# DVE's ordering against the Activation engine on the shared transpose and layer-0 PSUM banks, in a raw-semaphore three-layer CIN and MLP kernel

A Trainium2 kernel in raw Bass, reviewed for correctness before it was run.

## The reference

~~~python
import numpy as np
import jax
import jax.numpy as jnp
def _softmax(x, axis=-1):
    return jax.nn.softmax(x, axis=axis)
def _gelu(x):
    return jax.nn.gelu(x, approximate=True)
def _silu(x):
    return jax.nn.silu(x)
def _sigmoid(x):
    return jax.nn.sigmoid(x)
def _layernorm(x, axis=-1, eps=1e-05):
    m = jnp.mean(x, axis=axis, keepdims=True)
    v = jnp.var(x, axis=axis, keepdims=True)
    return (x - m) / jnp.sqrt(v + eps)
def _scatter_add(tgt, idx, src, axis=0):
    return tgt.at[idx].add(src)
def _segment_sum(src, seg, n):
    return jax.ops.segment_sum(src, seg, n)
kernel_name = 'mk_dlrm_tower_d1_rec_r8_c8d416'
def setup_inputs(seed: int=0):
    np.random.seed(seed)
    _w = jnp.asarray
    def _rec_inputs():
        import jax
        import jax.numpy as jnp
        _tk = jax.random.key(seed)
        dense_ctx = jax.random.normal(jax.random.fold_in(_tk, 190), (512, 16), jnp.float32)
        ids = jnp.stack([jax.random.randint(jax.random.fold_in(_tk, 200 + f), (512,), 0, v, jnp.int32) for f, v in enumerate([1000, 1250, 125000, 1250, 1000, 1250, 1250, 125000, 1250, 125000, 125000, 125000, 12500, 1000, 125000, 125000, 12500, 1000, 1250, 125000, 1250, 125000, 12500, 1250, 12500, 125000, 1000, 1000, 1250, 1000, 1250, 12500, 1000, 1250, 1000, 125000, 1000, 1000, 125000])], axis=1)
        tbl_0 = 0.05 * jax.random.normal(jax.random.fold_in(_tk, 500 + 0), (1000, 16), jnp.float32)
        tbl_1 = 0.05 * jax.random.normal(jax.random.fold_in(_tk, 500 + 1), (1250, 16), jnp.float32)
        tbl_2 = 0.05 * jax.random.normal(jax.random.fold_in(_tk, 500 + 2), (125000, 16), jnp.float32)
        tbl_3 = 0.05 * jax.random.normal(jax.random.fold_in(_tk, 500 + 3), (1250, 16), jnp.float32)
        tbl_4 = 0.05 * jax.random.normal(jax.random.fold_in(_tk, 500 + 4), (1000, 16), jnp.float32)
        tbl_5 = 0.05 * jax.random.normal(jax.random.fold_in(_tk, 500 + 5), (1250, 16), jnp.float32)
        tbl_6 = 0.05 * jax.random.normal(jax.random.fold_in(_tk, 500 + 6), (1250, 16), jnp.float32)
        tbl_7 = 0.05 * jax.random.normal(jax.random.fold_in(_tk, 500 + 7), (125000, 16), jnp.float32)
        tbl_8 = 0.05 * jax.random.normal(jax.random.fold_in(_tk, 500 + 8), (1250, 16), jnp.float32)
        tbl_9 = 0.05 * jax.random.normal(jax.random.fold_in(_tk, 500 + 9), (125000, 16), jnp.float32)
        tbl_10 = 0.05 * jax.random.normal(jax.random.fold_in(_tk, 500 + 10), (125000, 16), jnp.float32)
        tbl_11 = 0.05 * jax.random.normal(jax.random.fold_in(_tk, 500 + 11), (125000, 16), jnp.float32)
        tbl_12 = 0.05 * jax.random.normal(jax.random.fold_in(_tk, 500 + 12), (12500, 16), jnp.float32)
        tbl_13 = 0.05 * jax.random.normal(jax.random.fold_in(_tk, 500 + 13), (1000, 16), jnp.float32)
        tbl_14 = 0.05 * jax.random.normal(jax.random.fold_in(_tk, 500 + 14), (125000, 16), jnp.float32)
        tbl_15 = 0.05 * jax.random.normal(jax.random.fold_in(_tk, 500 + 15), (125000, 16), jnp.float32)
        tbl_16 = 0.05 * jax.random.normal(jax.random.fold_in(_tk, 500 + 16), (12500, 16), jnp.float32)
        tbl_17 = 0.05 * jax.random.normal(jax.random.fold_in(_tk, 500 + 17), (1000, 16), jnp.float32)
        tbl_18 = 0.05 * jax.random.normal(jax.random.fold_in(_tk, 500 + 18), (1250, 16), jnp.float32)
        tbl_19 = 0.05 * jax.random.normal(jax.random.fold_in(_tk, 500 + 19), (125000, 16), jnp.float32)
        tbl_20 = 0.05 * jax.random.normal(jax.random.fold_in(_tk, 500 + 20), (1250, 16), jnp.float32)
        tbl_21 = 0.05 * jax.random.normal(jax.random.fold_in(_tk, 500 + 21), (125000, 16), jnp.float32)
        tbl_22 = 0.05 * jax.random.normal(jax.random.fold_in(_tk, 500 + 22), (12500, 16), jnp.float32)
        tbl_23 = 0.05 * jax.random.normal(jax.random.fold_in(_tk, 500 + 23), (1250, 16), jnp.float32)
        tbl_24 = 0.05 * jax.random.normal(jax.random.fold_in(_tk, 500 + 24), (12500, 16), jnp.float32)
        tbl_25 = 0.05 * jax.random.normal(jax.random.fold_in(_tk, 500 + 25), (125000, 16), jnp.float32)
        tbl_26 = 0.05 * jax.random.normal(jax.random.fold_in(_tk, 500 + 26), (1000, 16), jnp.float32)
        tbl_27 = 0.05 * jax.random.normal(jax.random.fold_in(_tk, 500 + 27), (1000, 16), jnp.float32)
        tbl_28 = 0.05 * jax.random.normal(jax.random.fold_in(_tk, 500 + 28), (1250, 16), jnp.float32)
        tbl_29 = 0.05 * jax.random.normal(jax.random.fold_in(_tk, 500 + 29), (1000, 16), jnp.float32)
        tbl_30 = 0.05 * jax.random.normal(jax.random.fold_in(_tk, 500 + 30), (1250, 16), jnp.float32)
        tbl_31 = 0.05 * jax.random.normal(jax.random.fold_in(_tk, 500 + 31), (12500, 16), jnp.float32)
        tbl_32 = 0.05 * jax.random.normal(jax.random.fold_in(_tk, 500 + 32), (1000, 16), jnp.float32)
        tbl_33 = 0.05 * jax.random.normal(jax.random.fold_in(_tk, 500 + 33), (1250, 16), jnp.float32)
        tbl_34 = 0.05 * jax.random.normal(jax.random.fold_in(_tk, 500 + 34), (1000, 16), jnp.float32)
        tbl_35 = 0.05 * jax.random.normal(jax.random.fold_in(_tk, 500 + 35), (125000, 16), jnp.float32)
        tbl_36 = 0.05 * jax.random.normal(jax.random.fold_in(_tk, 500 + 36), (1000, 16), jnp.float32)
        tbl_37 = 0.05 * jax.random.normal(jax.random.fold_in(_tk, 500 + 37), (1000, 16), jnp.float32)
        tbl_38 = 0.05 * jax.random.normal(jax.random.fold_in(_tk, 500 + 38), (125000, 16), jnp.float32)
        _rk = jax.random.fold_in(_tk, 7)
        W_top1 = 0.05 * jax.random.normal(jax.random.fold_in(_tk, 801), (400, 512), jnp.float32)
        W_top2 = 0.0441942 * jax.random.normal(jax.random.fold_in(_tk, 802), (512, 256), jnp.float32)
        W_top3 = 0.0625 * jax.random.normal(jax.random.fold_in(_tk, 803), (256, 1), jnp.float32)
        b_top1 = jnp.zeros((512,), jnp.float32)
        b_top2 = jnp.zeros((256,), jnp.float32)
        return (dense_ctx, ids, tbl_0, tbl_1, tbl_2, tbl_3, tbl_4, tbl_5, tbl_6, tbl_7, tbl_8, tbl_9, tbl_10, tbl_11, tbl_12, tbl_13, tbl_14, tbl_15, tbl_16, tbl_17, tbl_18, tbl_19, tbl_20, tbl_21, tbl_22, tbl_23, tbl_24, tbl_25, tbl_26, tbl_27, tbl_28, tbl_29, tbl_30, tbl_31, tbl_32, tbl_33, tbl_34, tbl_35, tbl_36, tbl_37, tbl_38, W_top1, b_top1, W_top2, b_top2, W_top3)
    dense_ctx, ids, tbl_0, tbl_1, tbl_2, tbl_3, tbl_4, tbl_5, tbl_6, tbl_7, tbl_8, tbl_9, tbl_10, tbl_11, tbl_12, tbl_13, tbl_14, tbl_15, tbl_16, tbl_17, tbl_18, tbl_19, tbl_20, tbl_21, tbl_22, tbl_23, tbl_24, tbl_25, tbl_26, tbl_27, tbl_28, tbl_29, tbl_30, tbl_31, tbl_32, tbl_33, tbl_34, tbl_35, tbl_36, tbl_37, tbl_38, W_top1, b_top1, W_top2, b_top2, W_top3 = _rec_inputs()
    def _L0_rec_setup():
        import jax, jax.numpy as jnp
        import numpy as np
        B, F0, D = (512, 39, 16)
        CIN = [128, 128, 128]
        def _cin_layer(X0, Xi, W, b):
            H = W.shape[0]
            F0_, Fi = (X0.shape[1], Xi.shape[1])
            Wr = W.reshape(H, F0_, Fi)
            return jnp.einsum('hjk,bjd,bkd->bhd', Wr, X0, Xi) + b[None, :, None]
        key = jax.random.key(seed)
        ks = jax.random.split(key, 4)
        x = jax.random.normal(ks[0], (B, F0, D), dtype=jnp.float32)
        fields = [F0] + CIN
        inp = {'embedded_features': x}
        for i in range(len(CIN)):
            cin = F0 * fields[i]
            cout = fields[i + 1]
            kw = jax.random.fold_in(ks[1], i)
            inp[f'W{i}'] = jax.random.normal(kw, (cout, cin), dtype=jnp.float32) / np.sqrt(cin)
            inp[f'b{i}'] = jnp.zeros((cout,), dtype=jnp.float32)
        return inp
    _L0_rec_all = _L0_rec_setup()
    _L0_rec_in = {k: v for k, v in _L0_rec_all.items() if k in ('W0', 'b0', 'W1', 'b1', 'W2', 'b2')}
    del _L0_rec_all
    return {'dense_ctx': dense_ctx, 'ids': ids, 'tbl_0': tbl_0, 'tbl_1': tbl_1, 'tbl_2': tbl_2, 'tbl_3': tbl_3, 'tbl_4': tbl_4, 'tbl_5': tbl_5, 'tbl_6': tbl_6, 'tbl_7': tbl_7, 'tbl_8': tbl_8, 'tbl_9': tbl_9, 'tbl_10': tbl_10, 'tbl_11': tbl_11, 'tbl_12': tbl_12, 'tbl_13': tbl_13, 'tbl_14': tbl_14, 'tbl_15': tbl_15, 'tbl_16': tbl_16, 'tbl_17': tbl_17, 'tbl_18': tbl_18, 'tbl_19': tbl_19, 'tbl_20': tbl_20, 'tbl_21': tbl_21, 'tbl_22': tbl_22, 'tbl_23': tbl_23, 'tbl_24': tbl_24, 'tbl_25': tbl_25, 'tbl_26': tbl_26, 'tbl_27': tbl_27, 'tbl_28': tbl_28, 'tbl_29': tbl_29, 'tbl_30': tbl_30, 'tbl_31': tbl_31, 'tbl_32': tbl_32, 'tbl_33': tbl_33, 'tbl_34': tbl_34, 'tbl_35': tbl_35, 'tbl_36': tbl_36, 'tbl_37': tbl_37, 'tbl_38': tbl_38, 'W_top1': W_top1, 'b_top1': b_top1, 'W_top2': W_top2, 'b_top2': b_top2, 'W_top3': W_top3, 'L0_rec_W0': _L0_rec_in['W0'], 'L0_rec_b0': _L0_rec_in['b0'], 'L0_rec_W1': _L0_rec_in['W1'], 'L0_rec_b1': _L0_rec_in['b1'], 'L0_rec_W2': _L0_rec_in['W2'], 'L0_rec_b2': _L0_rec_in['b2']}
def reference(dense_ctx, ids, tbl_0, tbl_1, tbl_2, tbl_3, tbl_4, tbl_5, tbl_6, tbl_7, tbl_8, tbl_9, tbl_10, tbl_11, tbl_12, tbl_13, tbl_14, tbl_15, tbl_16, tbl_17, tbl_18, tbl_19, tbl_20, tbl_21, tbl_22, tbl_23, tbl_24, tbl_25, tbl_26, tbl_27, tbl_28, tbl_29, tbl_30, tbl_31, tbl_32, tbl_33, tbl_34, tbl_35, tbl_36, tbl_37, tbl_38, W_top1, b_top1, W_top2, b_top2, W_top3, L0_rec_W0, L0_rec_b0, L0_rec_W1, L0_rec_b1, L0_rec_W2, L0_rec_b2):
    import jax
    import jax.numpy as jnp
    def _L0_rec_ref(embedded_features, W0, b0, W1, b1, W2, b2):
        import jax, jax.numpy as jnp
        import numpy as np
        B, F0, D = (512, 39, 16)
        CIN = [128, 128, 128]
        def _cin_layer(X0, Xi, W, b):
            H = W.shape[0]
            F0_, Fi = (X0.shape[1], Xi.shape[1])
            Wr = W.reshape(H, F0_, Fi)
            return jnp.einsum('hjk,bjd,bkd->bhd', Wr, X0, Xi) + b[None, :, None]
        X0 = embedded_features
        Ws = [(W0, b0), (W1, b1), (W2, b2)]
        Xi = X0
        res = []
        for W, b in Ws:
            Xi = _cin_layer(X0, Xi, W, b)
            res.append(Xi.sum(axis=2))
        return jnp.concatenate(res, axis=1)
    e = jnp.stack([tbl_0[ids[:, 0]], tbl_1[ids[:, 1]], tbl_2[ids[:, 2]], tbl_3[ids[:, 3]], tbl_4[ids[:, 4]], tbl_5[ids[:, 5]], tbl_6[ids[:, 6]], tbl_7[ids[:, 7]], tbl_8[ids[:, 8]], tbl_9[ids[:, 9]], tbl_10[ids[:, 10]], tbl_11[ids[:, 11]], tbl_12[ids[:, 12]], tbl_13[ids[:, 13]], tbl_14[ids[:, 14]], tbl_15[ids[:, 15]], tbl_16[ids[:, 16]], tbl_17[ids[:, 17]], tbl_18[ids[:, 18]], tbl_19[ids[:, 19]], tbl_20[ids[:, 20]], tbl_21[ids[:, 21]], tbl_22[ids[:, 22]], tbl_23[ids[:, 23]], tbl_24[ids[:, 24]], tbl_25[ids[:, 25]], tbl_26[ids[:, 26]], tbl_27[ids[:, 27]], tbl_28[ids[:, 28]], tbl_29[ids[:, 29]], tbl_30[ids[:, 30]], tbl_31[ids[:, 31]], tbl_32[ids[:, 32]], tbl_33[ids[:, 33]], tbl_34[ids[:, 34]], tbl_35[ids[:, 35]], tbl_36[ids[:, 36]], tbl_37[ids[:, 37]], tbl_38[ids[:, 38]]], axis=1)
    z = _L0_rec_ref(e, L0_rec_W0, L0_rec_b0, L0_rec_W1, L0_rec_b1, L0_rec_W2, L0_rec_b2)
    z = z.reshape(z.shape[0], -1)
    h = jnp.concatenate([z, dense_ctx], axis=1)
    h = jnp.maximum(h @ W_top1 + b_top1, 0.0)
    h = jnp.maximum(h @ W_top2 + b_top2, 0.0)
    y = h @ W_top3
    return y
_drawn_inputs = setup_inputs
def setup_inputs(seed=0):
    import zlib
    import numpy as np
    out = dict(_drawn_inputs(seed))
    spreads = {'b_top1': (0.0, 0.1),
     'b_top2': (0.0, 0.1),
     'L0_rec_b0': (0.0, 0.1),
     'L0_rec_b1': (0.0, 0.1),
     'L0_rec_b2': (0.0, 0.1)}
    factors = {'tbl_0': 8.0,
     'tbl_1': 5.827,
     'tbl_2': 5.312,
     'tbl_3': 7.027,
     'tbl_4': 8.0,
     'tbl_5': 8.0,
     'tbl_6': 8.0,
     'tbl_7': 6.841,
     'tbl_8': 8.0,
     'tbl_9': 8.0,
     'tbl_10': 8.0,
     'tbl_11': 6.657,
     'tbl_12': 8.0,
     'tbl_13': 8.0,
     'tbl_14': 4.509,
     'tbl_15': 5.831,
     'tbl_16': 8.0,
     'tbl_17': 8.0,
     'tbl_18': 8.0,
     'tbl_19': 5.936,
     'tbl_20': 7.137,
     'tbl_21': 8.0,
     'tbl_22': 8.0,
     'tbl_23': 8.0,
     'tbl_24': 8.0,
     'tbl_25': 7.452,
     'tbl_26': 5.842,
     'tbl_27': 8.0,
     'tbl_28': 8.0,
     'tbl_29': 8.0,
     'tbl_30': 6.984,
     'tbl_31': 6.623,
     'tbl_32': 8.0,
     'tbl_33': 6.797,
     'tbl_34': 8.0,
     'tbl_35': 7.382,
     'tbl_36': 8.0,
     'tbl_37': 6.762,
     'tbl_38': 8.0,
     'L0_rec_W0': 3.32}
    for name, (base, spread) in spreads.items():
        noise = np.random.default_rng([zlib.crc32(name.encode()), seed]).standard_normal(out[name].shape)
        drawn = base * np.exp(spread * noise) if base else spread * noise
        out[name] = jnp.asarray(drawn.astype(out[name].dtype))
    for name, factor in factors.items():
        out[name] = (out[name] * factor).astype(out[name].dtype)
    return out
~~~

## The kernel before

This version failed with a data race:

~~~text
PsumBankConflict: PSUM bank conflict (core 0): Activation READ(ps_tr) and the earlier DVE READ(ps_tr) both use PSUM bank 6, partitions 0-31, and nothing orders them: the earlier instruction is DVE instruction #54 and engine Activation is only synchronized with DVE instructions through #53. Two engines may not access one 2048-byte PSUM bank within the same 32-partition quadrant at the same time, reads included and whether or not their bytes overlap (here partitions 0-127 on DVE and 0-127 on Activation): the bank is one single-ported RAM per partition and the hardware does not arbitrate. On trn2 the NEFF runs to completion and NRT reports TRAINIUM_NC_ERROR_TYPE_PSUM_COLLISION (NRT_EXEC_COMPLETED_WITH_ERR, code 1004), a colliding read can return corrupted data and a colliding Activation or DVE write is mostly dropped; measured for every pairing of a PE write, an Activation read or write and a DVE read or write in one block, clean across quadrants and across banks. Order the two with a semaphore wait, or put them on different banks. (neuron-cc's scheduler fences such pairs, in a pass concourse does not run; Tile serializes the accesses to each PSUM bank.)
Prior Instruction I-3157 : DVE TensorTensor wait:S[xt_turned]>=1 out=[dt.float32@bd_set:[[2560, 128], [320, 4], [1, 312]]] in=[dt.float32@ps_tr_set:[[512, 128], [40, 4], [1, 39], [0, 8]], dt.float32@mask_set:[[8, 128], [0, 4], [0, 39], [1, 8]]] op=AluOpType.mult  update:S[bd_made]++1
[cut]
~~~

~~~python
from contextlib import ExitStack
import concourse.bass as bass
from concourse import mybir
ALU = mybir.AluOpType
ACT = mybir.ActivationFunctionType
AX_X = mybir.AxisListType.X
F32 = mybir.dt.float32
F32R = mybir.dt.float32r
I32 = mybir.dt.int32
P = 128
B = 512
F = 39
D = 16
H = 128
TB = P // D
BLOCKS = B // P
TILES = P // TB
QT = 4
QUADS = TILES // QT
QN = QT * P
SHIFTS = (F + 1) // 2
SPC = 3
CHUNKS = -(-SHIFTS // SPC)
REP = SPC * F
SETS = 4
PER_SET = D // SETS
SIZES = [4] * 9 + [3]
FIRST = [sum(SIZES[:g]) for g in range(len(SIZES))]
GROUPS = len(SIZES)
YBANKS = 5
KIND = "ADAADADAAD"
DVE_GROUPS = [g for g in range(GROUPS) if KIND[g] == "D"]
ACT_GROUPS = [g for g in range(GROUPS) if KIND[g] == "A"]
POOLED = 4
DVE_STEPS = sum(SIZES[g] for g in DVE_GROUPS)
DVE_DONE = {g: sum(SIZES[x] for x in DVE_GROUPS if x <= g) for g in DVE_GROUPS}
ACT_STEPS = len(ACT_GROUPS)
POOL_STEPS = POOLED - 1
JOIN_STEPS = ACT_STEPS - POOLED + 4
GATHERS = [list(range(F))[4 * t:4 * t + 4] for t in range(TILES)]
PREP_W1 = GROUPS
PREP_W2 = GROUPS
PREP_W0 = 2
PREP = PREP_W1 + PREP_W2 + PREP_W0 + 1
def chunk_rows(c):
    return F * min(SPC, SHIFTS - SPC * c)
def build(nc, dense_ctx, ids, tables, W_top1, b_top1, W_top2, b_top2, W_top3, W0, b0, W1, b1, W2, b2, out):
    K1 = W_top1.shape[0]
    M1 = W_top1.shape[1]
    M2 = W_top2.shape[1]
    C = dense_ctx.shape[1]
    MC1, MC2 = M1 // P, M2 // P
    w2t_dram = nc.dram_tensor("w2t_dram", (P, F * H), F32, kind="Internal").ap()
    dense_t_dram = nc.dram_tensor("dense_t_dram", (C, B), F32, kind="Internal").ap()
    with ExitStack() as ctx:
        def sb(name, shape, dt=F32):
            return ctx.enter_context(nc.sbuf_tensor(name, shape, dt))
        def sem(name):
            return ctx.enter_context(nc.semaphore(name))
        ps_y = ctx.enter_context(nc.psum_tensor("ps_y", [P, YBANKS, 512], F32))
        ps_x1 = ctx.enter_context(nc.psum_tensor("ps_x1", [P, 512], F32))
        ps_tr = ctx.enter_context(nc.psum_tensor("ps_tr", [P, 512], F32))
        ps_g = ctx.enter_context(nc.psum_tensor("ps_g", [P, 512], F32))
        w1_hi = sb("w1_hi", [P, F * H], F32R)
        w1_lo = sb("w1_lo", [P, F * H], F32R)
        w0t = sb("w0t", [P, CHUNKS, H])
        g_all = sb("g_all", [P, F + 1, B])
        x0 = sb("x0", [P, TILES * P])
        bz = sb("bz", [P, 2, CHUNKS, QN])
        emb = sb("emb", [P, SPC, F, D])
        ids_cur = sb("ids_cur", [P, F], I32)
        ident = sb("ident", [P, P])
        mask = sb("mask", [P, TB])
        x1_hi = sb("x1_hi", [P, 2, QN], F32R)
        x1_lo = sb("x1_lo", [P, 2, QN], F32R)
        xt = sb("xt", [P, 2, QT, F])
        bd = sb("bd", [P, 2, QT, F + 1, TB])
        prod = sb("prod", [P, ACT_STEPS, 4 * H])
        part = sb("part", [P, 2, 4 * H])
        acc = sb("acc", [P, 2, 2, H])
        x2 = sb("x2", [P, 2, H])
        r1 = sb("r1", [P, B])
        r3 = w0t[:].rearrange("p c h -> p (c h)")[:, 0:B]
        dense_sb = sb("dense_sb", [P, BLOCKS, C])
        b1_row = sb("b1_row", [P, H])
        b0_col = sb("b0_col", [P, 1])
        b2_col = sb("b2_col", [P, 1])
        b02_sum = sb("b02_sum", [P, 2])
        bt1 = sb("bt1", [P, MC1])
        bt2 = sb("bt2", [P, MC2])
        wt3 = sb("wt3", [P, MC2])
        y_row = part[:, 0, :]
        flat_g = g_all[:].rearrange("p j b -> p (j b)")
        w1_in = flat_g[:, 0:F * H]
        w2_in = flat_g[:, F * H:2 * F * H]
        w2_out = flat_g[:, 2 * F * H:3 * F * H]
        dense_out = flat_g[0:C, 3 * F * H:3 * F * H + B]
        w0_in = flat_g[:, 3 * F * H + B:3 * F * H + B + F * F]
        w0_sym = bz[:].rearrange("p a c n -> p (a c n)")[:, CHUNKS * QN:CHUNKS * QN + SHIFTS * F]
        late = bz[:].rearrange("p a c n -> p (a c n)")
        w2t = late[:, 0:F * H]
        dense_t = late[0:C, F * H:F * H + B]
        wt2 = late[:, F * H + B:F * H + B + MC1 * M2].rearrange("p (c m) -> p c m", c=MC1)
        wt1 = x0[:].rearrange("p (c m) -> p c m", m=M1)
        h1 = g_all
        h2 = g_all[:, MC1:MC1 + MC2, :]
        ids_ld = sem("ids_ld")
        w0_ld, w1_ld, w2_ld, small_ld = sem("w0_ld"), sem("w1_ld"), sem("w2_ld"), sem("small_ld")
        ident_zero, ident_made = sem("ident_zero"), sem("ident_made")
        mask_made = sem("mask_made")
        w0_summed = sem("w0_summed")
        bsum_made = sem("bsum_made")
        ones_made = sem("ones_made")
        prep_tr, prep_act, prep_dve = sem("prep_tr"), sem("prep_act"), sem("prep_dve")
        w2_saved = sem("w2_saved")
        gathered = sem("gathered")
        emb_made = sem("emb_made")
        emb_turned, x0_made = sem("emb_turned"), sem("x0_made")
        shifted = [sem("shifted_0"), sem("shifted_1")]
        z_made, x1_summed = sem("z_made"), sem("x1_summed")
        x1_hi_made, x1_lo_made = sem("x1_hi_made"), sem("x1_lo_made")
        xt_turned, xt_made, bd_made = sem("xt_turned"), sem("xt_made"), sem("bd_made")
        y_made = sem("y_made")
        dve_step, act_step, pool_step = sem("dve_step"), sem("act_step"), sem("pool_step")
        join_step = sem("join_step")
        g_summed, g_kept = sem("g_summed"), sem("g_kept")
        late_w2, late_mlp = sem("late_w2"), sem("late_mlp")
        r1_done, r3_summed, r3_made = sem("r1_done"), sem("r3_summed"), sem("r3_made")
        h1_summed, h1_made = sem("h1_summed"), sem("h1_made")
        h2_summed, h2_made = sem("h2_summed"), sem("h2_made")
        y_summed, y_out, stored = sem("y_summed"), sem("y_out"), sem("stored")
        block = ctx.enter_context(nc.Block())
        @block.sync
        def _(sp):
            def shift_fields(qi):
                for s in range(SHIFTS):
                    lo = (s % SPC) * F
                    sp.dma_start(bz[lo:lo + F, qi % 2, s // SPC, :],
                                 x0[s:s + F, qi * QN:(qi + 1) * QN]).then_inc(shifted[qi % 2], 16)
            sp.dma_start(ids_cur[:], ids[0:P, :]).then_inc(ids_ld, 16)
            sp.dma_start(w0_in, W0).then_inc(w0_ld, 16)
            sp.dma_start(w1_in, W1).then_inc(w1_ld, 16)
            sp.dma_start(w2_in, W2).then_inc(w2_ld, 16)
            sp.dma_start(dense_sb[:], dense_ctx.rearrange("(c p) d -> p c d", p=P)).then_inc(small_ld, 16)
            sp.dma_start(b1_row[:], b1.rearrange("(a h) -> a h", a=1).broadcast_to([P, H])).then_inc(small_ld, 16)
            for dst, src in ((b0_col[:], b0), (b2_col[:], b2), (bt1[:], b_top1), (bt2[:], b_top2)):
                sp.dma_start(dst, src.rearrange("(c p) -> p c", p=P),
                             allow_slow_non_contiguous=True).then_inc(small_ld, 16)
            sp.dma_start(wt3[:], W_top3.rearrange("(c p) a -> p (c a)", p=P),
                         allow_slow_non_contiguous=True).then_inc(small_ld, 16)
            sp.wait_ge(x0_made, SETS)
            shift_fields(0)
            sp.wait_ge(prep_act, PREP)
            sp.dma_start(w2t_dram, w2_out).then_inc(w2_saved, 16)
            sp.dma_start(dense_t_dram, dense_out).then_inc(w2_saved, 16)
            def block_loads(bt, last):
                if not last:
                    sp.wait_ge(gathered, 16 * F * (bt + 1))
                    sp.dma_start(ids_cur[:], ids[bass.ds((bt + 1) * P, P), :]).then_inc(ids_ld, 16)
                for qi in range(QUADS if not last else QUADS - 1):
                    sp.wait_ge(x1_summed, QUADS * bt + qi)
                    if qi == QUADS - 1:
                        sp.wait_ge(x0_made, SETS * (bt + 2))
                    shift_fields((qi + 1) % QUADS)
            with sp.Fori(0, BLOCKS - 1) as bt:
                block_loads(bt, False)
            block_loads(BLOCKS - 1, True)
            sp.wait_ge(x1_summed, BLOCKS * QUADS)
            sp.wait_ge(w2_saved, 32)
            sp.dma_start(w2t, w2t_dram).then_inc(late_w2, 16)
            sp.dma_start(dense_t, dense_t_dram).then_inc(late_mlp, 16)
            sp.dma_start(wt1[:, 0:K1 // P, :],
                         W_top1[0:K1 // P * P, :].rearrange("(c p) m -> p c m", p=P)).then_inc(late_mlp, 16)
            sp.dma_start(wt1[0:C, K1 // P, :], W_top1[K1 // P * P:K1, :]).then_inc(late_mlp, 16)
            sp.dma_start(wt2, W_top2.rearrange("(c p) m -> p c m", p=P)).then_inc(late_mlp, 16)
            sp.wait_ge(y_out, 1)
            sp.dma_start(out.rearrange("b a -> a b"), y_row[0:1, :]).then_inc(stored, 16)
            sp.wait_ge(stored, 16)
        @block.gpsimd
        def _(pool):
            def gather(f):
                pool.indirect_dma_start(
                    out=emb[:, 0, f, :], out_offset=None, in_=tables[f],
                    in_offset=bass.IndirectOffsetOnAxis(ap=ids_cur[:, f:f + 1], axis=0),
                ).then_inc(gathered, 16)
            nc.gpsimd.memset(ident[:], 0.0).then_inc(ident_zero, 1)
            pool.wait_ge(ident_zero, 1)
            nc.gpsimd.affine_select(out=ident[:], in_=ident[:], compare_op=ALU.not_equal, fill=1.0, base=0,
                                    pattern=[[-1, P]], channel_multiplier=1).then_inc(ident_made, 1)
            pool.wait_ge(ids_ld, 16)
            for f in range(F):
                gather(f)
            pool.sem_inc(pool_step, POOL_STEPS)
            def sum_tile(bt, tau):
                T = TILES * bt + tau
                n = POOL_STEPS * (T + 1)
                a = ACT_STEPS * (T + 1)
                part_t = part[:, tau % 2, :]
                pool.wait_ge(act_step, a + 2)
                pool.wait_ge(join_step, JOIN_STEPS * T)
                nc.gpsimd.tensor_tensor(part_t, prod[:, 0, :], prod[:, 1, :], ALU.add).then_inc(pool_step, 1)
                for k in range(2, POOLED):
                    pool.wait_ge(act_step, a + k + 1)
                    pool.wait_ge(pool_step, n + k - 1)
                    nc.gpsimd.tensor_tensor(part_t, part_t, prod[:, k, :], ALU.add).then_inc(pool_step, 1)
            def block_sums(bt, last):
                for tau in range(TILES):
                    if not last and tau == 0:
                        pool.wait_ge(ids_ld, 16 * (bt + 2))
                        pool.wait_ge(emb_turned, SETS * (bt + 1))
                    sum_tile(bt, tau)
                    if not last:
                        for f in GATHERS[tau]:
                            gather(f)
            with pool.Fori(0, BLOCKS - 1) as bt:
                block_sums(bt, False)
            block_sums(BLOCKS - 1, True)
        @block.scalar
        def _(act):
            def keep_x0(bt, s):
                act.wait_ge(emb_turned, SETS * bt + s + 1)
                dst = x0[0:REP].rearrange("p (t d b) -> p d t b", d=D, b=TB)[:, PER_SET * s:PER_SET * (s + 1)]
                src = ps_tr[0:REP].rearrange("p (d t b) -> p d t b", d=PER_SET, b=TB)
                nc.scalar.copy(dst, src).then_inc(x0_made, 1)
            def keep_xt(q, par):
                act.wait_ge(xt_turned, q + 1)
                src = ps_tr[:, 0:QT * (F + 1)].rearrange("p (t j) -> p t j", t=QT)[:, :, 0:F]
                nc.scalar.copy(xt[:, par], src).then_inc(xt_made, 1)
            def keep_x1(q, par):
                act.wait_ge(x1_summed, q + 1)
                nc.scalar.activation(x1_hi[:, par, :], ps_x1[:], ACT.Identity,
                                     bias=b0_col[:, 0:1]).then_inc(x1_hi_made, 1)
            for n in range(PREP):
                act.wait_ge(prep_tr, n + 1)
                bank = ps_y[:, n % YBANKS, :]
                if n < PREP_W1 + PREP_W2:
                    g = n % GROUPS
                    cols = slice(FIRST[g] * H, (FIRST[g] + SIZES[g]) * H)
                    dst, src = (w1_hi if n < PREP_W1 else w2_out)[:, cols], bank[:, 0:SIZES[g] * H]
                elif n < PREP - 1:
                    c = 4 * (n - PREP_W1 - PREP_W2)
                    full = [x for x in range(c, min(c + 4, CHUNKS)) if chunk_rows(x) == REP]
                    dst, src = w0t[0:REP, c:c + len(full), :], bank[0:REP, 0:len(full) * H]
                    if c + 4 >= CHUNKS:
                        r = chunk_rows(CHUNKS - 1)
                        nc.scalar.copy(w0t[0:r, CHUNKS - 1, :], bank[0:r, len(full) * H:(len(full) + 1) * H])
                    src = src.rearrange("p (c h) -> p c h", h=H)
                else:
                    dst, src = dense_out, bank[0:C, :]
                nc.scalar.copy(dst, src).then_inc(prep_act, 1)
            act.wait_ge(small_ld, 16 * 7)
            nc.scalar.mul(b02_sum[:, 0:1], b0_col[:], float(D))
            nc.scalar.mul(b02_sum[:, 1:2], b2_col[:], float(D)).then_inc(bsum_made, 1)
            for s in range(SETS):
                keep_x0(0, s)
            keep_xt(0, 0)
            keep_x1(0, 0)
            act.wait_ge(w2_saved, 32)
            act.sem_inc(act_step, ACT_STEPS)
            def scale_groups(bt, qi, ti):
                T = TILES * bt + QT * qi + ti
                for k, g in enumerate(ACT_GROUPS):
                    act.wait_ge(y_made, GROUPS * T + g + 1)
                    if k < POOLED:
                        act.wait_ge(pool_step, POOL_STEPS * T + max(k, 1))
                    else:
                        act.wait_ge(join_step, JOIN_STEPS * T + k - POOLED + 1)
                    for m in range(SIZES[g]):
                        ins = nc.scalar.activation(prod[:, k, m * H:(m + 1) * H],
                                                   ps_y[:, g % YBANKS, m * H:(m + 1) * H], ACT.Copy,
                                                   scale=xt[:, qi % 2, ti, FIRST[g] + m:FIRST[g] + m + 1])
                    ins.then_inc(act_step, 1)
            def keep_g(bt, tau):
                act.wait_ge(g_summed, TILES * bt + tau + 1)
                src = ps_g[:, 0:(F + 1) * TB].rearrange("p (j b) -> p j b", b=TB)
                nc.scalar.copy(g_all[:, :, bass.ds(P * bt + TB * tau, TB)], src).then_inc(g_kept, 1)
            def block_scales(bt, last):
                for tau in range(TILES):
                    qi, ti = tau // QT, tau % QT
                    q = QUADS * bt + qi
                    nxt = not (last and qi == QUADS - 1)
                    if ti == 0:
                        act.wait_ge(xt_made, q + 1)
                    scale_groups(bt, qi, ti)
                    if tau >= 1:
                        keep_g(bt, tau - 1)
                    if ti == 1 and nxt:
                        act.wait_ge(dve_step, DVE_STEPS * (QT * q + 1))
                        keep_xt(q + 1, (qi + 1) % 2)
                    if ti == 2 and qi < QUADS - 1:
                        act.wait_ge(y_made, GROUPS * QT * q)
                        keep_x1(q + 1, (qi + 1) % 2)
                    if qi == QUADS - 2 and ti >= 2 and not last:
                        act.wait_ge(z_made, CHUNKS * QUADS * (bt + 1))
                        keep_x0(bt + 1, 2 * (ti - 2))
                        keep_x0(bt + 1, 2 * (ti - 2) + 1)
                if not last:
                    act.wait_ge(y_made, GROUPS * QT * (QUADS * bt + QUADS - 1))
                    keep_x1(QUADS * (bt + 1), 0)
                keep_g(bt, TILES - 1)
            with act.Fori(0, BLOCKS - 1) as bt:
                block_scales(bt, False)
            block_scales(BLOCKS - 1, True)
            act.wait_ge(bsum_made, 1)
            act.wait_ge(r3_summed, 1)
            nc.scalar.activation(r3[:], ps_x1[:], ACT.Identity, bias=b02_sum[:, 1:2]).then_inc(r3_made, 1)
            for m in range(MC1):
                act.wait_ge(h1_summed, m + 1)
                nc.scalar.activation(h1[:, m, :], ps_y[:, m, :], ACT.Relu, bias=bt1[:, m:m + 1]).then_inc(h1_made, 1)
            for m in range(MC2):
                act.wait_ge(h2_summed, m + 1)
                src = ps_y[:, YBANKS - 1, :] if m == 0 else ps_g[:]
                nc.scalar.activation(h2[:, m, :], src, ACT.Relu, bias=bt2[:, m:m + 1]).then_inc(h2_made, 1)
            act.wait_ge(y_summed, 1)
            nc.scalar.copy(y_row[0:1, :], ps_tr[0:1, :]).then_inc(y_out, 1)
        @block.vector
        def _(dve):
            dve.wait_ge(ident_made, 1)
            nc.vector.tensor_reduce(mask[:], ident[:].rearrange("p (m c) -> p c m", c=TB), AX_X,
                                    ALU.add).then_inc(mask_made, 1)
            dve.wait_ge(mask_made, 1)
            for par in range(2):
                ins = nc.vector.tensor_copy(bd[:, par, :, F, :], mask[:, None, :].broadcast_to([P, QT, TB]))
            ins.then_inc(ones_made, 1)
            dve.wait_ge(w0_ld, 16)
            step = F + 1
            ins = nc.vector.tensor_copy(w0_sym[:, 0:F], w0_in[:, 0:step * (F - 1) + 1:step])
            for s in range(1, SHIFTS):
                n = F - s
                o = s * F
                nc.vector.tensor_tensor(w0_sym[:, o:o + n], w0_in[:, s:s + step * (n - 1) + 1:step],
                                        w0_in[:, F * s:F * s + step * (n - 1) + 1:step], ALU.add)
                a = step * n + s - F
                b = step * n + F * s - F * F
                ins = nc.vector.tensor_tensor(w0_sym[:, o + n:o + F], w0_in[:, a:a + step * (s - 1) + 1:step],
                                              w0_in[:, b:b + step * (s - 1) + 1:step], ALU.add)
            ins.then_inc(w0_summed, 1)
            for n in range(PREP_W1):
                dve.wait_ge(prep_act, n + 1)
                cols = slice(FIRST[n] * H, (FIRST[n] + SIZES[n]) * H)
                nc.vector.tensor_tensor(w1_lo[:, cols], ps_y[:, n % YBANKS, 0:SIZES[n] * H],
                                        w1_hi[:, cols], ALU.subtract).then_inc(prep_dve, 1)
            def multiply(q, par, qi, chunks):
                for c in chunks:
                    r = chunk_rows(c)
                    nc.vector.tensor_tensor(bz[0:r, par, c, :], bz[0:r, par, c, :],
                                            x0[0:r, qi * QN:(qi + 1) * QN], ALU.mult).then_inc(z_made, 1)
            def spread(q, par):
                dve.wait_ge(xt_turned, q + 1)
                src = ps_tr[:, 0:QT * (F + 1)].rearrange("p (t j) -> p t j", t=QT)[:, :, 0:F]
                nc.vector.tensor_tensor(bd[:, par, :, 0:F, :],
                                        src[:, :, :, None].broadcast_to([P, QT, F, TB]),
                                        mask[:, None, None, :].broadcast_to([P, QT, F, TB]),
                                        ALU.mult).then_inc(bd_made, 1)
            def split_x1(q, par):
                dve.wait_ge(x1_summed, q + 1)
                nc.vector.tensor_reduce(r1[:, bass.ds(QT * TB * q, QT * TB)].rearrange("p (t b) -> p t b", b=TB),
                                        ps_x1[:].rearrange("p (t d b) -> p t b d", d=D, b=TB), AX_X, ALU.add)
                dve.wait_ge(x1_hi_made, q + 1)
                nc.vector.scalar_tensor_tensor(out=x1_lo[:, par, :], in0=ps_x1[:], scalar=b0_col[:, 0:1],
                                               in1=x1_hi[:, par, :], op0=ALU.add,
                                               op1=ALU.subtract).then_inc(x1_lo_made, 1)
            def repeat_rows(bt):
                dve.wait_ge(gathered, 16 * F * (bt + 1))
                rows = emb[:].rearrange("p r f d -> p r (f d)")
                nc.vector.tensor_copy(rows[:, 1:SPC], rows[:, 0:1].broadcast_to([P, SPC - 1, F * D])).then_inc(emb_made, 1)
            repeat_rows(0)
            dve.wait_ge(small_ld, 16 * 7)
            spread(0, 0)
            dve.wait_ge(shifted[0], 16 * SHIFTS)
            multiply(0, 0, 0, range(CHUNKS))
            split_x1(0, 0)
            dve.sem_inc(dve_step, DVE_STEPS)
            dve.sem_inc(join_step, JOIN_STEPS)
            def join(bt, tau, step):
                T = TILES * bt + tau
                par = tau % 2
                n = JOIN_STEPS * (T + 1)
                s = part[:, par, :]
                wide = ACT_STEPS - POOLED
                if step == 0:
                    dve.wait_ge(pool_step, POOL_STEPS * (T + 2))
                else:
                    dve.wait_ge(join_step, n + step)
                if step < wide:
                    dve.wait_ge(act_step, ACT_STEPS * (T + 1) + POOLED + step + 1)
                    ins = nc.vector.tensor_tensor(s, s, prod[:, POOLED + step, :], ALU.add)
                elif step == wide:
                    ins = nc.vector.tensor_tensor(s[:, 0:2 * H], s[:, 0:2 * H], s[:, 2 * H:4 * H], ALU.add)
                elif step == wide + 1:
                    ins = nc.vector.tensor_tensor(s[:, 0:H], s[:, 0:H], s[:, H:2 * H], ALU.add)
                elif step == wide + 2:
                    dve.wait_ge(dve_step, DVE_STEPS * (T + 2))
                    ins = nc.vector.tensor_tensor(s[:, 0:H], s[:, 0:H], acc[:, par, 0, :], ALU.add)
                else:
                    dve.wait_ge(g_summed, T if tau == 0 else T - 1)
                    ins = nc.vector.tensor_tensor(x2[:, par, :], s[:, 0:H], acc[:, par, 1, :], ALU.add)
                ins.then_inc(join_step, 1)
            def scale_and_sum(bt, tau, extra=(), rows_of=None):
                qi, ti = tau // QT, tau % QT
                T = TILES * bt + tau
                n = DVE_STEPS * (T + 1)
                done = 0
                joined = 0 if tau else JOIN_STEPS
                for g in DVE_GROUPS:
                    dve.wait_ge(y_made, GROUPS * T + g + 1)
                    for m in range(SIZES[g]):
                        j = FIRST[g] + m
                        a = acc[:, tau % 2, done % 2, :]
                        y = ps_y[:, g % YBANKS, m * H:(m + 1) * H]
                        x = xt[:, qi % 2, ti, j:j + 1]
                        dve.wait_ge(dve_step, n + done - 1)
                        if done == 1:
                            ins = nc.vector.tensor_scalar(a, y, x, None, ALU.mult)
                        else:
                            ins = nc.vector.scalar_tensor_tensor(
                                out=a, in0=y, scalar=x, in1=b1_row[:] if done == 0 else a,
                                op0=ALU.mult, op1=ALU.add)
                        ins.then_inc(dve_step, 1)
                        done += 1
                        if g >= DVE_GROUPS[1] and joined < JOIN_STEPS:
                            join(bt, tau - 1, joined)
                            joined += 1
                    if g == DVE_GROUPS[2] and extra:
                        multiply(*extra)
                    if g == DVE_GROUPS[2] and rows_of is not None:
                        repeat_rows(rows_of)
            def block_sums(bt, last):
                for tau in range(TILES):
                    qi, ti = tau // QT, tau % QT
                    q = QUADS * bt + qi
                    nq, npar = (qi + 1) % QUADS, (qi + 1) % 2
                    nxt = not (last and qi == QUADS - 1)
                    late_q = 1 if qi == QUADS - 1 else 0
                    if ti == 0:
                        dve.wait_ge(xt_made, q + 1)
                    if ti == 2 and not late_q:
                        scale_and_sum(bt, tau, (q + 1, npar, nq, range(5, CHUNKS)),
                                      bt + 1 if qi == QUADS - 2 and not last else None)
                    else:
                        scale_and_sum(bt, tau)
                    if tau == TILES - 1:
                        for step in range(JOIN_STEPS):
                            join(bt, tau, step)
                    if nxt and ti == late_q:
                        dve.wait_ge(shifted[npar], 16 * SHIFTS * (2 * bt + (qi + 1) // 2 + 1))
                        multiply(q + 1, npar, nq, range(0, 3))
                    if nxt and ti == late_q + 1:
                        multiply(q + 1, npar, nq, range(3, CHUNKS if late_q else 5))
                    if nxt and ti == 1:
                        dve.wait_ge(g_summed, QT * q)
                        spread(q + 1, npar)
                    if nxt and ti == (3 if late_q else 2):
                        split_x1(q + 1, npar)
            with dve.Fori(0, BLOCKS - 1) as bt:
                block_sums(bt, False)
            block_sums(BLOCKS - 1, True)
            dve.wait_ge(bsum_made, 1)
            dve.wait_ge(x1_lo_made, BLOCKS * QUADS)
            nc.vector.tensor_scalar(r1[:], r1[:], b02_sum[:, 0:1], None, ALU.add).then_inc(r1_done, 1)
        @block.tensor
        def _(pe):
            def turn_embeddings(bt, s):
                for m in range(PER_SET):
                    src = emb[:].rearrange("p r f d -> p (r f) d")[:, :, PER_SET * s + m]
                    ins = nc.tensor.transpose(ps_tr[0:REP, m * P:(m + 1) * P], src, ident[:])
                ins.then_inc(emb_turned, 1)
            def turn_x(qi):
                for t in range(QT):
                    n = (qi * QT + t) * P
                    ins = nc.tensor.transpose(ps_tr[:, t * (F + 1):t * (F + 1) + F], x0[0:F, n:n + P],
                                              ident[0:F, 0:F])
                ins.then_inc(xt_turned, 1)
            def layer0(q, par, chunks):
                for c in chunks:
                    r = chunk_rows(c)
                    pe.wait_ge(z_made, CHUNKS * q + c + 1)
                    ins = nc.tensor.matmul(ps_x1[:], w0t[0:r, c, :], bz[0:r, par, c, :],
                                           start=c == 0, stop=c == CHUNKS - 1)
                if c == CHUNKS - 1:
                    ins.then_inc(x1_summed, 1)
            pe.wait_ge(ident_made, 1)
            for n in range(PREP):
                if n >= YBANKS:
                    pe.wait_ge(prep_act, n - YBANKS + 1)
                    if n - YBANKS < PREP_W1:
                        pe.wait_ge(prep_dve, n - YBANKS + 1)
                bank = ps_y[:, n % YBANKS, :]
                if n < PREP_W1 + PREP_W2:
                    if n == 0:
                        pe.wait_ge(w1_ld, 16)
                    if n == PREP_W1:
                        pe.wait_ge(w2_ld, 16)
                    g = n % GROUPS
                    src = w1_in if n < PREP_W1 else w2_in
                    for m in range(SIZES[g]):
                        j = FIRST[g] + m
                        ins = nc.tensor.transpose(bank[:, m * H:(m + 1) * H], src[:, j * H:(j + 1) * H], ident[:])
                elif n < PREP - 1:
                    pe.wait_ge(w0_summed, 1)
                    c0 = 4 * (n - PREP_W1 - PREP_W2)
                    for c in range(c0, min(c0 + 4, CHUNKS)):
                        r = chunk_rows(c)
                        ins = nc.tensor.transpose(bank[0:r, (c - c0) * H:(c - c0 + 1) * H],
                                                  w0_sym[:, c * REP:c * REP + r], ident[:])
                else:
                    pe.wait_ge(small_ld, 16 * 7)
                    for c in range(BLOCKS):
                        ins = nc.tensor.transpose(bank[0:C, c * P:(c + 1) * P], dense_sb[:, c, :], ident[:])
                ins.then_inc(prep_tr, 1)
            pe.wait_ge(emb_made, 1)
            for s in range(SETS):
                if s:
                    pe.wait_ge(x0_made, s)
                turn_embeddings(0, s)
            pe.wait_ge(x0_made, SETS)
            turn_x(0)
            pe.wait_ge(prep_act, PREP)
            layer0(0, 0, range(CHUNKS))
            pe.wait_ge(prep_dve, PREP_W1)
            def layer1(bt, qi, ti):
                T = TILES * bt + QT * qi + ti
                n = slice(ti * P, (ti + 1) * P)
                for g in range(GROUPS):
                    before, t = (g - YBANKS, T) if g >= YBANKS else (g + YBANKS, T - 1)
                    if KIND[before] == "D":
                        pe.wait_ge(dve_step, DVE_STEPS * (t + 1) + DVE_DONE[before])
                    else:
                        pe.wait_ge(act_step, ACT_STEPS * (t + 1) + ACT_GROUPS.index(before) + 1)
                    cols = slice(FIRST[g] * H, (FIRST[g] + SIZES[g]) * H)
                    y = ps_y[:, g % YBANKS, 0:SIZES[g] * H]
                    hi, lo = x1_hi[:, qi % 2, n], x1_lo[:, qi % 2, n]
                    nc.tensor.matmul(y, hi, w1_hi[:, cols], start=True, stop=False)
                    nc.tensor.matmul(y, hi, w1_lo[:, cols], start=False, stop=False)
                    nc.tensor.matmul(y, lo, w1_hi[:, cols], start=False, stop=True).then_inc(y_made, 1)
            def sum_d(bt, tau):
                T = TILES * bt + tau
                qi, ti = tau // QT, tau % QT
                pe.wait_ge(join_step, JOIN_STEPS * (T + 2))
                pe.wait_ge(bd_made, QUADS * bt + qi + 1)
                pe.wait_ge(g_kept, T)
                nc.tensor.matmul(ps_g[:, 0:(F + 1) * TB], x2[:, tau % 2, :],
                                 bd[:, qi % 2, ti].rearrange("p j b -> p (j b)"),
                                 start=True, stop=True).then_inc(g_summed, 1)
            def block_products(bt, last):
                for tau in range(TILES):
                    qi, ti = tau // QT, tau % QT
                    q = QUADS * bt + qi
                    nxt = not (last and qi == QUADS - 1)
                    if ti == 0:
                        pe.wait_ge(x1_lo_made, q + 1)
                    layer1(bt, qi, ti)
                    if ti == 1 and nxt:
                        pe.wait_ge(xt_made, q + 1)
                        pe.wait_ge(bd_made, q + 1)
                        pe.wait_ge(x0_made, SETS * (bt + (2 if qi == QUADS - 1 else 1)))
                    if tau >= 1:
                        sum_d(bt, tau - 1)
                    if ti == 1 and nxt:
                        turn_x((qi + 1) % QUADS)
                    if nxt and qi < QUADS - 1 and ti in (1, 2):
                        if ti == 1:
                            pe.wait_ge(x1_lo_made, q + 1)
                        layer0(q + 1, (qi + 1) % 2, range(0, 3) if ti == 1 else range(3, CHUNKS))
                    if qi == QUADS - 2 and ti >= 2 and not last:
                        for s in (2 * (ti - 2), 2 * (ti - 2) + 1):
                            if s == 0:
                                pe.wait_ge(emb_made, bt + 2)
                                pe.wait_ge(xt_made, q + 2)
                                pe.wait_ge(bd_made, q + 2)
                            else:
                                pe.wait_ge(x0_made, SETS * (bt + 1) + s)
                            turn_embeddings(bt + 1, s)
                if not last:
                    pe.wait_ge(x1_lo_made, QUADS * (bt + 1))
                    layer0(QUADS * (bt + 1), 0, range(CHUNKS))
                sum_d(bt, TILES - 1)
            with pe.Fori(0, BLOCKS - 1) as bt:
                block_products(bt, False)
            block_products(BLOCKS - 1, True)
            def mlp1(c, rows, z, start, stop):
                for m in range(MC1):
                    ins = nc.tensor.matmul(ps_y[:, m, :], wt1[0:rows, c, m * P:(m + 1) * P], z,
                                           start=start, stop=stop)
                    if stop:
                        ins.then_inc(h1_summed, 1)
            pe.wait_ge(late_mlp, 64)
            pe.wait_ge(r1_done, 1)
            pe.wait_ge(act_step, ACT_STEPS * (BLOCKS * TILES + 1))
            pe.wait_ge(dve_step, DVE_STEPS * (BLOCKS * TILES + 1))
            mlp1(0, P, r1[:], True, False)
            mlp1(3, C, dense_t, False, False)
            pe.wait_ge(late_w2, 16)
            pe.wait_ge(g_kept, BLOCKS * TILES)
            mlp1(1, P, g_all[:, F, :], False, False)
            for j in range(F):
                ins = nc.tensor.matmul(ps_x1[:], w2t[:, j * H:(j + 1) * H], g_all[:, j, :],
                                       start=j == 0, stop=j == F - 1)
            ins.then_inc(r3_summed, 1)
            pe.wait_ge(r3_made, 1)
            mlp1(2, P, r3[:], False, True)
            for m in range(MC2):
                dst = ps_y[:, YBANKS - 1, :] if m == 0 else ps_g[:]
                for c in range(MC1):
                    if m == 0:
                        pe.wait_ge(h1_made, c + 1)
                    ins = nc.tensor.matmul(dst, wt2[:, c, m * P:(m + 1) * P], h1[:, c, :],
                                           start=c == 0, stop=c == MC1 - 1)
                ins.then_inc(h2_summed, 1)
            for m in range(MC2):
                pe.wait_ge(h2_made, m + 1)
                ins = nc.tensor.matmul(ps_tr[0:1, :], wt3[:, m:m + 1], h2[:, m, :], start=m == 0, stop=m == MC2 - 1)
            ins.then_inc(y_summed, 1)
_TABLES = [f"tbl_{f}" for f in range(F)]
_REST = ["W_top1", "b_top1", "W_top2", "b_top2", "W_top3", "L0_rec_W0", "L0_rec_b0", "L0_rec_W1", "L0_rec_b1",
         "L0_rec_W2", "L0_rec_b2"]
def kernel(**inputs):
    import numpy as _np
    import concourse.bacc as _bacc
    from concourse import mybir as _mybir
    from concourse.bass_utils import run_bass_kernel_spmd as _run
    nc = _bacc.Bacc("TRN2", target_bir_lowering=False, num_devices=1)
    arrays, aps = {}, {}
    for name in ["dense_ctx", "ids"] + _TABLES + _REST:
        a = _np.ascontiguousarray(inputs[name])
        arrays[f"in_{name}"] = a
        aps[name] = nc.dram_tensor(f"in_{name}", a.shape, _mybir.dt.from_np(a.dtype), kind="ExternalInput").ap()
    out = nc.dram_tensor("out_y", (B, 1), F32, kind="ExternalOutput").ap()
    build(nc, aps["dense_ctx"], aps["ids"], [aps[t] for t in _TABLES], *[aps[n] for n in _REST], out)
    r = _run(nc, [arrays], core_ids=[0])
    return r.results[0]["out_y"]
~~~

## The change

Two PSUM banks, `ps_tr` and `ps_x1`, are each read by both the Activation engine and DVE after PE fills them. The change makes Activation read first and DVE second: `spread` starts on `xt_made` instead of `xt_turned`, and `split_x1` starts on `x1_hi_made` instead of `x1_summed`. Both new semaphores are raised by the Activation read itself, so each also implies that PE has finished the bank. The rest of the pipeline keeps its order and its counts.

~~~diff
--- before.py
+++ after.py
@@ -345,19 +345,18 @@
                     r = chunk_rows(c)
                     nc.vector.tensor_tensor(bz[0:r, par, c, :], bz[0:r, par, c, :],
                                             x0[0:r, qi * QN:(qi + 1) * QN], ALU.mult).then_inc(z_made, 1)
             def spread(q, par):
-                dve.wait_ge(xt_turned, q + 1)
+                dve.wait_ge(xt_made, q + 1)
                 src = ps_tr[:, 0:QT * (F + 1)].rearrange("p (t j) -> p t j", t=QT)[:, :, 0:F]
                 nc.vector.tensor_tensor(bd[:, par, :, 0:F, :],
                                         src[:, :, :, None].broadcast_to([P, QT, F, TB]),
                                         mask[:, None, None, :].broadcast_to([P, QT, F, TB]),
                                         ALU.mult).then_inc(bd_made, 1)
             def split_x1(q, par):
-                dve.wait_ge(x1_summed, q + 1)
+                dve.wait_ge(x1_hi_made, q + 1)
                 nc.vector.tensor_reduce(r1[:, bass.ds(QT * TB * q, QT * TB)].rearrange("p (t b) -> p t b", b=TB),
                                         ps_x1[:].rearrange("p (t d b) -> p t b d", d=D, b=TB), AX_X, ALU.add)
-                dve.wait_ge(x1_hi_made, q + 1)
                 nc.vector.scalar_tensor_tensor(out=x1_lo[:, par, :], in0=ps_x1[:], scalar=b0_col[:, 0:1],
                                                in1=x1_hi[:, par, :], op0=ALU.add,
                                                op1=ALU.subtract).then_inc(x1_lo_made, 1)
             def repeat_rows(bt):
~~~

## The check

The check is the build for the chip, then a run in the instruction-level simulator with its race detector on. The run must end, and the outputs must be finite and agree with the reference within bounds. The ways it can end:

A. it passes
B. a data race: two accesses to the same memory (SBUF, PSUM or DRAM) that nothing orders, a PSUM bank conflict among them
C. a semaphore race: a wait that different increments can meet, or an increment or clear that is not ordered with a wait and can change what the wait sees
D. deadlock or hang: instructions wait on each other for ever, whether the build finds the cycle, the simulator stops, or the run times out
E. NaN or inf turns up in an output or on the way
F. wrong values: finite, but they differ from the reference by more than the check allows
G. a read of memory that was never written or still holds another tile's data, or an access out of bounds
H. the build refuses the kernel: no space, an operand or instruction that the hardware rules do not allow, or a check of the builder such as low-precision accumulation
I. the chip stops the program with an error

## The review, before the run

The earlier run stopped at DVE #54, which is `spread(0, 0)`: 3 mask and `bd` instructions, 39 for `w0_sym`, 10 for `w1_lo`, 1 for `repeat_rows`, then this one. Everything from there on, all of the main loop included, is unproven and must be traced too.

**`ps_tr` (bank 6).** The cycle is now PE `turn_x`, ACT `keep_xt`, then DVE `spread` on `dve.wait_ge(xt_made, q + 1)`. The next PE write is `turn_x` (waits `xt_made` and `bd_made` at `q + 1`) or `turn_embeddings` with s = 0 (waits both at `q + 2`). Later sets wait `x0_made`. At qi = 3, `turn_x(0)` waits `x0_made >= 4*(bt+2)`, so all four `keep_x0` reads are over. The final `y` write follows `bd_made >= 16`, which `sum_d` has waited for.

**`ps_x1`.** ACT reads and raises `x1_hi_made`. DVE then makes both its reads and raises `x1_lo_made`. `layer0(q+1)` waits `x1_lo_made >= q+1`, both at ti = 1 and at the block end. The bank rule in the Trainium skill's "PSUM — Partial Sum Buffer" covers reads against reads, and these are now ordered.

**`ps_y`.** `KIND` has period five, so banks 0, 2 and 3 are read only by ACT and banks 1 and 4 only by DVE in the loop. In preparation both read a bank, but DVE waits `prep_act`, and PE waits `prep_dve` before writing that bank again. `ps_g` is read only by ACT, and `sum_d` waits `g_kept >= T`.

**Deadlock from the later waits.**
- `spread(q+1)` at ti = 1 needs `keep_xt(q+1)`. ACT reaches that after `scale_groups` and `keep_g(tau-1)`, which need PE `sum_d(tau-1)` and DVE's joins in the same `scale_and_sum`. Those joins precede `spread`.
- `split_x1(q+1)` at ti = 2 needs `layer0` chunks 3–6. These need z chunks 5 and 6, multiplied inside `scale_and_sum` before the split.
- At the block end, z is complete at tau = 14. PE runs `layer0` before `sum_d(15)`, and ACT runs `keep_x1` before `keep_g(15)`. No cycle.
- Tau = 10 is the tightest place. `repeat_rows` needs gathers that Pool issues after tile 9; PE's first embedding turn needs `emb_made`; ACT's `keep_x0` follows `keep_x1(3)`, whose `layer0` PE has already issued. It resolves.

**Counts.** After tile T: `act_step` 6(T+2), `dve_step` 15(T+2), `pool_step` 3(T+2), `join_step` 6(T+2), `y_made` 10(T+1). The initial `sem_inc` values 6, 15, 3 and 6 satisfy the T = 0 waits. The end waits of 6·65 and 15·65 are met exactly. `shifted` rises 320 per quad, and the factor `2*bt + (qi+1)//2 + 1` matches all four cases. `small_ld` has 7 DMAs, `late_mlp` 4 and `w2_saved` 2, each waited in full.

**Reuse.**
- `bz`: each shift waits until the same-parity quad has been summed. `w0_sym` in parity 1 is protected by `prep_act >= PREP`.
- `x0`: rewritten only after `z_made >= 28(bt+1)`; `turn_x(3)` precedes the embedding turns on PE.
- `x1_hi`: guarded by `y_made >= 40q`. `x1_lo` inherits that guard through `x1_hi_made`.
- `bd`: `g_summed >= 4q`. `x2`: `g_summed >= T-1`. `part` and `prod`: `join_step` and `pool_step`.
- `g_all`: ACT waits `w2_saved` before the first `keep_g`. The late weights over `bz` and `x0` wait `x1_summed >= 16`.

**Same-engine hazards.** The `acc` chain waits `n + done - 1`, the joins wait `join_step`, and `r1` waits `x1_lo_made`.

**Values and initialisation.** Shifts 0–19 cover every unordered pair of 39 fields, and the wrapped diagonals of `w0_sym` index correctly. All biases enter once, with the factor D for `r1` and `r3`. The hi/lo products drop only lo·lo. `keep_xt` and `spread` skip the unwritten 40th column, and chunk 6 uses 78 rows throughout. Allocation is unchanged and about 212.5 KB per partition; the earlier version already got past the build.

**Least trusted:** tau = 10 and 11, where x0, `emb` and `ps_tr` change block while quad 3 is being prepared. It relies on ordering through several engines. The earlier message, with ACT synchronised to DVE only "through #53" by way of PE, suggests the detector follows such chains.

A 0.82, B 0.07, C 0.02, D 0.04, E 0.01, F 0.02, G 0.01, H 0.01, I 0.00

Forecast: A

## The result

The version passed the check.

## Why

The earlier message decides which fault had to go. Counting DVE's instructions gives three for the mask and `bd`, 39 for `w0_sym`, ten for `w1_lo` and one for `repeat_rows`. The next, #54, is `spread(0, 0)`, and the printed `wait:S[xt_turned]>=1` agrees. ACT was known to follow DVE only "through #53": `emb_made` reaches ACT by way of PE and `emb_turned`. Nothing ordered #54 against ACT's own read of `ps_tr`.

**`ps_tr`.** PE raises `xt_turned`, `keep_xt` waits for it, reads the bank and raises `xt_made`. `spread` now begins with `dve.wait_ge(xt_made, q + 1)`. The PSUM page of the Trainium skill states that an update attached to an engine instruction fires when the instruction completes, so ACT's read is over by then. PE's write is ordered too, because ACT waited for it. After a `turn_x`, PE's next write to the bank comes after `bd_made` (`q + 1` before the next `turn_x`, `q + 2` before the first embedding turn, 16 in the last `sum_d` before the final `y` product), and `bd_made` now implies `xt_made`. Waiting for `q` in `spread` would have accepted the previous turn and brought the conflict back. For PE, `xt_made` by itself does not cover DVE's read; `bd_made` does, and `sum_d(bt, tau - 1)`, which stands before `turn_x`, waits for the same count.

**`ps_x1`.** `keep_x1` waits for `x1_summed` and raises `x1_hi_made`. `split_x1` waits for that before its `tensor_reduce`. In the old order the reduction waited only for `x1_summed`, so it was equally unordered against `keep_x1`; the second wait stood one instruction too late. `layer0` refills the bank only after `x1_lo_made`, which comes after both DVE reads.

**No new cycle.** The later waits make DVE depend on ACT.
- At ti = 1, ACT reaches `keep_xt(q + 1)` after `keep_g(tau - 1)`. That needs PE's `sum_d(tau - 1)`, hence the six joins of the previous tile. DVE issues those inside `scale_and_sum`, before `spread`.
- `keep_xt` also waits for `DVE_STEPS * (QT * q + 1)`, reached when tile 4q - 1 ends, long before.
- At ti = 2, `keep_x1(q + 1)` needs all seven z chunks: 0 to 2 come at ti = 0, 3 and 4 at ti = 1, and 5 and 6 inside `scale_and_sum`, ahead of `split_x1`.
- For the last quad of a block, z is complete at ti = 2 and `split_x1` stands at ti = 3, after the joins of tile 15.

Moving `spread` ahead of `scale_and_sum(bt, tau)` would have hung. In PE's order, layer 1's group 6 waits for the DVE step of group 1 in that tile, and `turn_x` follows layer 1. DVE would sit at `spread` before issuing that step, so `xt_turned` and `xt_made` would never come.

**Buffer reuse.** `x1_lo` has no wait of its own against PE. It is safe because in the loop ACT waits `y_made >= GROUPS * QT * q` before `keep_x1(q + 1)` raises `x1_hi_made`, and at that count PE has finished with the same-parity half.

**What is not settled.** Only the `ps_tr` conflict was reported, in text that is cut. The `ps_x1` conflict follows from the old code, but a version with only one of the two edits is not run. The pass shows that the main loop, tail and numerics meet the check on the tested inputs; the margin is not shown.

## On a chip

The PSUM page of the Trainium skill says that ACT and DVE reads of one bank and quadrant collide on trn2; the semaphore order in the code excludes this for `ps_tr` and `ps_x1` whatever the timing. Nothing shown gives a chip run, so speed, the accuracy of the float32r hi/lo products and the margin against the bounds stay open there.

## The review in hindsight

The forecast was right. The deciding step was to place the reported instruction at `spread(0, 0)` and conclude that "all of the main loop included, is unproven", then to trace each PSUM bank from writer through its readers to the next writer.

The second useful step was to treat the stronger waits as a deadlock risk. The line "Those joins precede `spread`" closes the risk for `ps_tr`, and the z-chunk order closes it for `ps_x1`. It also saw that `x1_lo` inherits its reuse guard "through `x1_hi_made`".

The inference that the detector follows chains through a third engine, drawn from "through #53", fits the pass.

## What to carry to other kernels

When two engines read the same quadrants of one PSUM bank after a third fills it, starting both on the writer's semaphore with nothing else between them is a conflict, even though both only read. Let the second reader wait on the increment attached to the first reader's last read of the bank; that also carries the writer's order if the first reader waited for the writer. Make sure the next writer waits for the last reader. After moving a wait to a later event, walk every engine's program order again to see that the event does not depend on something the waiter issues afterwards.
